# A change to a kernel

A Trainium2 kernel in raw Bass. Each change is traced through the code before it is run; then its result is given, and at the end why.

## The kernel

This version passes the check below. Parts that the changes do not touch are left out, as marked.

~~~python
from contextlib import ExitStack
import numpy as np
import concourse.bass as bass
from concourse import mybir
ALU = mybir.AluOpType
ACT = mybir.ActivationFunctionType
AX_X = mybir.AxisListType.X
F32 = mybir.dt.float32
F32R = mybir.dt.float32r
BF16 = mybir.dt.bfloat16
P = 128
BATCH, SEQ, DM = 4, 1024, 128
TILES = SEQ // P
HALF = 512
HALVES = SEQ // HALF
TPH = HALF // P
STATES = 16
DT_RANK = 8
HEADS, HD = 16, 64
PAIRS = HEADS // 2
EXPERTS = 32
# ... lines 22 to 24 left out
SPLITS = PAIRS + 1
UNITS = EXPERTS * HALVES
HG_BUFS = 4
DOWN_LAG = 3
EPS = 1e-5
SCALE = HD ** -0.5
# ... lines 31 to 33 left out
C_B_IN, C_CONV_B, C_B_D1, C_B_D2, C_D, C_THETA, C_SIGN = range(7)
C_ALOG = 7
C_B1 = C_ALOG + STATES
C_QK = C_B1 + EXPERTS
NCOLS = C_QK + 4 * PAIRS
# ... lines 39 to 43 left out
QUARTER = P // 4
# ... lines 45 to 50 left out
def cuts(t):
    w = width(t)
    return [(k, min(k + HALF, w)) for k in range(0, w, HALF)]
def group_at(t):
    return t if t < TILES else TILES + 2 * (t - TILES)
PT_STEP = (TPH - 1, TILES - 1)
PT_BLOCKS = tuple(PT_STEP[c] * (TPH - 1) + TPH * (c + 1) for c in range(HALVES))
PV_ALL = TPH + TILES
PV_FIRST = (0, TPH)
def pv_place(c, j):
# ... lines 61 to 68 stand in the diff
PV_NEW_AT, PV_OLD_AT = (11, 12), (1, 3, 5, 7)
# ... lines 70 to 90 stand in the diff
            return (where or ctx).enter_context(nc.sbuf_tensor(name, shape, dt))
        def sem(name):
            return ctx.enter_context(nc.semaphore(name))
        ident = sb("ident", [P, P])
        row_masks = sb("row_masks", [P, HALF], BF16)
        fold32 = sb("fold32", [96, 32])
# ... lines 97 to 102 left out
        cols = sb("cols", [P, NCOLS])
        cos_t = sb("cos_t", [P, SEQ])
        sin_t = sb("sin_t", [P, SEQ])
# ... lines 106 to 138 left out
        k_low = [[sb(f"k_low{i}{h}", [P, SEQ], F32R) for h in range(2)] for i in range(2)]
# ... lines 140 to 157 left out
        state = sb("state", [P, 2, SEQ], F32, m_ctx)
        cs = sb("cs", [P, 2, SEQ], F32, m_ctx)
        g_tok = sb("g_tok", [P, TILES, P], F32, m_ctx)
        gT = sb("gT", [P, SEQ], F32, m_ctx)
        m_ctx.close()
        a_ctx = ExitStack()
# ... lines 164 to 172 stand in the diff
        k_high = [[sb(f"k_high{i}{h}", [P, SEQ], F32R, a_ctx) for h in range(2)] for i in range(2)]
        probs = sb("probs", [P, 2, SEQ], F32, a_ctx)
        probsT = [sb(f"probsT{c}", [P, 2, PT_BLOCKS[c], P], F32, a_ctx) for c in range(HALVES)]
        least = sb("least", [P, UNITS_A], F32, a_ctx)
        row_sums = sb("row_sums", [P, UNITS_A], F32, a_ctx)
        inverse = sb("inverse", [P, UNITS_A], F32, a_ctx)
        inverse_wide = sb("inverse_wide", [P, HALF], F32, a_ctx)
        factors = sb("factors", [P, HALF], F32, a_ctx)
# ... lines 181 to 215 left out
        sin_raw = sb("sin_raw", [P, SEQ], F32, s_ctx)
        s_ctx.close()
        ps = ctx.enter_context(nc.psum_tensor("ps", [P, 8, HALF], F32))
# ... lines 219 to 221 left out
        CTX_BANK, X_BANK = 6, 7
        passed, part_done, weights_in = sem("passed"), sem("part_done"), sem("weights_in")
        p_setup, v_setup, a_setup = sem("p_setup"), sem("v_setup"), sem("a_setup")
        first_in = sem("first_in")
        x_in = sem("x_in")
        v_step = sem("v_step")
        p_step = sem("p_step")
        a_step = sem("a_step")
        ms_ready, ms_plus, rstd_ready = sem("ms_ready"), sem("ms_plus"), sem("rstd_ready")
        partial_ready, global_sum = sem("partial_ready"), sem("global_sum")
        a_out, a_taken = sem("a_out"), sem("a_taken")
        v_out, v_taken = sem("v_out"), sem("v_taken")
        tok_ready, v_norm, yg_ready = sem("tok_ready"), sem("v_norm"), sem("yg_ready")
        bc_out, bc_ready, delta_ready = sem("bc_out"), sem("bc_ready"), sem("delta_ready")
        b_bcast, c_bcast, c_taken = sem("b_bcast"), sem("c_bcast"), sem("c_taken")
        decay_ready, bx_ready, scanned, cs_ready, cs_used = (
            sem("decay_ready"), sem("bx_ready"), sem("scanned"), sem("cs_ready"), sem("cs_used"))
        w_pair_in = [sem(f"w_pair_in{i}") for i in range(2)]
# ... lines 240 to 246 stand in the diff
        pv_out, inverted, inv_ready, ctx_ready = sem("pv_out"), sem("inverted"), sem("inv_ready"), sem("ctx_ready")
        acc_ready, resid_ready = sem("acc_ready"), sem("resid_ready")
        w12_in = [sem(f"w12_in{i}") for i in range(SLOTS)]
        router_out, aff_asked, aff_ready = sem("router_out"), sem("aff_asked"), sem("aff_ready")
        hid_out, hid_ready, gate_out, hg_ready, down_done = (
            sem("hid_out"), sem("hid_ready"), sem("gate_out"), sem("hg_ready"), sem("down_done"))
        an_split, hg_high_ready, hg_low_ready = sem("an_split"), sem("hg_high_ready"), sem("hg_low_ready")
        w12_high_ready, w12_split = sem("w12_high_ready"), sem("w12_split")
        gates_ready, g3_ready = sem("gates_ready"), sem("g3_ready")
        moe_taken, y_stored = sem("moe_taken"), sem("y_stored")
# ... lines 257 to 263 left out
        class Steps:
            def __init__(self, eng, s, base=0):
                self.eng, self.s, self.base, self.n = eng, s, base, 0
            def did(self, made):
                made.then_inc(self.s, 1)
                self.n += 1
            def wait(self):
                self.eng.wait_ge(self.s, self.base + self.n)
            def link(self, made):
                self.did(made)
# ... lines 274 to 279 stand in the diff
            eng.wait_ge(part_done, ENGINES * k)
            eng.sem_inc(passed, 1)
        R_CONV, R_GATED, R_BOTH, R_NEXT, R_NEXT_ALL, R_OUT = range(6)
        RSTDS = 6
        def root_at(b, k):
            return 2 + b * RSTDS + k + 1
# ... lines 286 to 299 left out
        def _(sp):
# ... lines 301 to 303 left out
            for dst, src in first_loads:
                sp.dma_start(dst, src).then_inc(first_in, 16)
            load_x(0)
            for dst, src in loads:
                sp.dma_start(dst, src).then_inc(weights_in, 16)
            part_end(sp, 1)
            with sp.Fori(0, BATCH) as b:
# ... lines 311 to 328 stand in the diff
                with sp.Fori(1, EXPERTS // SLOTS) as r:
                    for k in range(SLOTS):
                        sp.wait_ge(w12_split, b * EXPERTS + (r - 1) * SLOTS + k + 1)
                        sp.sem_inc(passed, 1)
                        sp.dma_start(w12[k][:, :, :], ins["w12"][bass.ds(r * SLOTS + k, 1), :, :, :].rearrange(
                            "o p s n -> p (o s) n")).then_inc(w12_in[k], 16)
                sp.wait_ge(v_taken, V_OUTS * (b + 1) + 2)
                sp.dma_start(out[bass.ds(b, 1), :, :].rearrange("o (i p) d -> p (o i) d", p=P), acc[:, :, :]
                             ).then_inc(y_stored, 16)
                part_end(sp, PARTS * b + 4)
            sp.wait_ge(x_in, 16 * (BATCH + 1))
            sp.wait_ge(y_stored, 16 * (BATCH + 1))
        def pool_copy(pool, dst, src):
            return pool.tensor_scalar(dst, src, 1.0, 0.0, ALU.mult, ALU.add)
        P_STEPS = 3
        @block.gpsimd
        def _(pool):
            for s, c in CREDITS:
                pool.sem_inc(s, c)
# ... lines 348 to 353 left out
            for i in range(2):
                pool.memset(k_low[i][0][HD:P, :].bitcast(F32), 0.0).then_inc(p_setup, 1)
            pool.wait_ge(p_setup, 3)
            for i in range(2):
                pool.memset(k_low[i][1][0:HD, :].bitcast(F32), 0.0).then_inc(p_setup, 1)
            pool.wait_ge(p_setup, 5)
            part_end(pool, 1)
            def inverse_root(at, n, eps=EPS):
                pool.wait_ge(ms_ready, at)
                pool.sem_inc(passed, 1)
                pool.tensor_scalar(ms[:, 0:n], ms[:, 0:n], eps, None, ALU.add).then_inc(ms_plus, 1)
                pool.wait_ge(ms_plus, at)
# ... lines 366 to 368 left out
            with pool.Fori(0, BATCH) as b:
# ... lines 370 to 375 left out
                pool.sem_inc(passed, 1)
                with pool.Fori(0, STATES // 2) as r:
                    for k in range(2):
# ... lines 379 to 382 left out
                        pool.tensor_tensor(cs[:, k, :], state[:, k, :], c_rows[:, k, :], ALU.mult).then_inc(cs_ready, 1)
# ... lines 384 to 388 left out
                pool.tensor_tensor(acc[:, :, :], xa[:, :, :], o_b_r.unsqueeze(1).broadcast_to((P, TILES, P)),
                                   ALU.add).then_inc(acc_ready, 1)
                def split_pair(s, turn_of, par, used):
                    pool.wait_ge(w_pair_in[par], 16 * (b * (SPLITS // 2 + (1 - par)) + turn_of + 1))
                    if used is not None:
                        pool.wait_ge(x_out, X_ALL * b + used)
                    pool.sem_inc(passed, 1)
                    pool_copy(pool, w_pair_high[par][:, :, :], w_pair[par][:, :, :]).then_inc(w_pair_high_ready, 1)
                    pool.wait_ge(w_pair_high_ready, SPLITS * b + s + 1)
                    pool.tensor_tensor(w_pair_low[par][:, :, :], w_pair[par][:, :, :],
                                       w_pair_high[par][:, :, :].bitcast(F32), ALU.subtract).then_inc(w_pair_split, 1)
                    pool.wait_ge(w_pair_split, SPLITS * b + s + 1)
                def widen(n, c, read):
                    pool.wait_ge(inverted, 2 * n + c + 1 + 2)
                    if read is not None:
                        pool.wait_ge(x_out, X_ALL * b + read + 1)
                    pool.sem_inc(passed, 1)
                    pool_copy(pool, inverse_wide[:, :].rearrange("p (t d) -> p t d", d=HD),
                              inverse[:, TILES * c:TILES * (c + 1)].unsqueeze(2).broadcast_to((P, TILES, HD))
                              ).then_inc(inv_ready, 1)
# ... lines 409 to 435 stand in the diff
                    inverse_root(root_at(b, R_NEXT_ALL), 1)
                    pool.wait_ge(rstd_ready, root_at(b, R_NEXT_ALL))
                def step(p, par, first):
                    n = b * PAIRS + p
                    if not first:
                        widen(n - 1, 1, x_at(p, "proj", 0, False, False) - 2)
                    prepare(p + 1, 1 - par, lambda k: x_at(p, "proj", k, first, False),
                            lambda: widen(n, 0, None if first else x_at(p, "old", 0, False, False)))
                split_pair(0, 0, 0, None)
# ... lines 445 to 451 stand in the diff
                        p = 2 * r + 1 + k
                        step(p, 1 - k, False)
                        split_pair(p + 2, r + 1 + k, 1 - k, x_at(p, "proj", 0, False, False))
                n = b * PAIRS + PAIRS - 1
                widen(n - 1, 1, x_at(PAIRS - 1, "old", 0, False, True) - 2)
                input_roots()
                widen(n, 0, x_at(PAIRS - 1, "old", 0, False, True))
                widen(n, 1, x_at(PAIRS - 1, "own", 0, False, True))
# ... lines 460 to 467 left out
                pool.sem_inc(passed, 1)
                with pool.Fori(0, EXPERTS // SLOTS) as r:
                    for k in range(SLOTS):
# ... lines 471 to 473 left out
                        pool.sem_inc(passed, 1)
                        pool_copy(pool, w12_high[k][:, :, :], w12[k][:, :, :]).then_inc(w12_high_ready, 1)
# ... lines 476 to 480 left out
        def _(act):
            act.wait_ge(first_in, 16 * len(first_loads))
            act.activation(exp_a[:, :], cols[:, C_ALOG:C_ALOG + STATES], ACT.Exp).then_inc(a_setup, 1)
            act.wait_ge(v_setup, V_ANGLES)
            act.activation(sin_raw[:, :], turns[:, 0, :], ACT.Sin).then_inc(a_setup, 1)
            act.activation(cos_t[:, :], turns[:, 1, :], ACT.Sin).then_inc(a_setup, 1)
            part_end(act, 1)
            def input_projection(at, normed):
                act.wait_ge(v_norm, normed)
                for c in range(2):
                    act.wait_ge(a_out, at + c + 1)
                    act.activation(xnT_m[:, c * HALF:(c + 1) * HALF], ps[:, c, :], ACT.Identity, bias=x_shift[:, :],
                                   scale=x_scale[:, :]).then_inc(a_taken, 1)
                for c in range(2):
                    act.wait_ge(a_out, at + 2 + c + 1)
                    act.activation(hpad[:, 1 + c * HALF:1 + (c + 1) * HALF], ps[:, c, :], ACT.Identity,
                                   bias=cols[:, C_B_IN:C_B_IN + 1]).then_inc(a_taken, 1)
            input_projection(0, 1)
            with act.Fori(0, BATCH) as b:
                def take(k, n, dst, func, bias=0.0, scale=1.0):
                    act.wait_ge(a_out, b * A_OUTS + k + 1)
                    act.activation(dst, ps[0:n, k % 2, :], func, bias=bias, scale=scale).then_inc(a_taken, 1)
# ... lines 503 to 510 left out
                act.activation(h_act[:, :], hc[:, :], ACT.Silu, bias=nmb[:, 0:1], scale=rstd[:, 0:1]).then_inc(a_step, 1)
# ... lines 512 to 520 left out
                act.activation(z_abs[:, :], z_abs[:, :], ACT.Exp, scale=-1.0).then_inc(a_step, 1)
                act.wait_ge(a_step, A_STEPS * b + 5)
                act.activation(sp_log[:, :], z_abs[:, :], ACT.Ln, bias=1.0).then_inc(a_step, 1)
                act.sem_inc(passed, 1)
# ... lines 525 to 529 left out
                act.sem_inc(passed, 1)
                with act.Fori(0, STATES // 2) as r:
                    for k in range(2):
                        n = b * STATES + 2 * r + k
                        act.wait_ge(scanned, n + 2)
                        act.activation(banks(0), delta[:, :], ACT.Exp,
                                       scale=neg_a[:, bass.ds(2 * r + k, 1)]).then_inc(decay_ready, 1)
                        act.wait_ge(c_bcast, n + 1)
                        act.wait_ge(cs_ready, n + 1)
                        act.activation(c_rows[:, k, :], banks(4), ACT.Copy).then_inc(c_taken, 1)
                for c in range(2):
                    take(12 + c, P, gT[:, c * HALF:(c + 1) * HALF], ACT.Identity)
                part_end(act, PARTS * b + 2)
                for c in range(2):
                    take(14 + c, P, xnT[:, c * HALF:(c + 1) * HALF], ACT.Identity)
                act.wait_ge(a_taken, b * A_OUTS + 16 + 2)
                act.activation(xn_high[:, :], xnT[:, :], ACT.Copy).then_inc(xn_high_ready, 1)
# ... lines 547 to 554 stand in the diff
                        act.wait_ge(inverted, 2 * n + t // TILES + 1)
                    act.activation(probs[:, t % 2, 0:width(t)], banks(2 * (t % 2))[:, 0:width(t)], ACT.Exp,
                                   bias=least[:, t:t + 1], scale=-1.0, accum_out=row_sums[:, t:t + 1]).then_inc(e_done, 1)
                def keep_turned(n, t):
                    i, h = unit(t)
                    c, first = divmod(i, TPH)
                    for k, (k0, k1) in enumerate(cuts(t)):
# ... lines 562 to 564 left out
                        at = PT_STEP[c] * first
                        dst = probsT[c][:, h, at + k0 // P:at + k1 // P, :].rearrange("p j q -> p (j q)")
                        act.activation(dst, ps[:, T_BANK + g % 2, 0:k1 - k0], ACT.Copy).then_inc(t_taken, 1)
                def keep_factors(n, c, x):
                    act.wait_ge(x_out, X_ALL * b + x + 1)
                    act.wait_ge(ctx_ready, 2 * n + c + 1)
                    act.activation(factors[:, :], ps[:, X_BANK, :], ACT.Copy).then_inc(x_taken, 1)
                def step(p, par, first, last):
                    n = b * PAIRS + p
                    for t in range(UNITS_A):
                        exponentials(n, t)
                        if t == SPREAD_AT[1] and not first:
                            keep_factors(n - 1, 1, x_at(p, "old", 0, first, last))
                        if t == SPREAD_AT[0]:
                            keep_factors(n, 0, x_at(p, "own", 0, first, last))
                        if t in HIGH_AT and not last:
                            high(n + 1, 1 - par, *HIGH_AT[t])
                        if t > 0:
                            keep_turned(n, t - 1)
                        elif not first:
                            keep_turned(n - 1, UNITS_A - 1)
# ... lines 586 to 599 left out
                act.activation(an_high[:, :], anT[:, :], ACT.Copy).then_inc(a_step, 1)
# ... lines 601 to 603 left out
                def gelu(e, c):
# ... lines 605 to 607 left out
                    act.sem_inc(passed, 1)
                    act.activation(hid[:, c, :], ps[:, c, :], ACT.Gelu,
                                   bias=cols[:, bass.ds(C_B1 + e, 1)]).then_inc(hid_ready, 1)
                def high_of_hg(e, buf, c):
# ... lines 612 to 614 left out
                    act.activation(hg_high[:, buf, :], hg[:, buf, :], ACT.Copy).then_inc(hg_high_ready, 1)
                act.sem_inc(passed, 1)
# ... lines 617 to 634 left out
                for c in range(2):
                    act.activation(moeT[:, c * HALF:(c + 1) * HALF], ps[:, 4 + c, :], ACT.Identity).then_inc(moe_taken, 1)
                part_end(act, PARTS * b + 4)
        @block.vector
        def _(dve):
# ... lines 640 to 645 left out
            for k in range(2):
# ... lines 647 to 651 left out
                if k:
                    slink(dve.tensor_scalar(turns[:, k, :], turns[:, k, :], float(np.pi / 2), None, ALU.add))
                slink(dve.tensor_scalar(turns[:, k, :], turns[:, k, :], PI_BELOW, -PI_BELOW, ALU.min, ALU.max))
            assert su.n == V_ANGLES, su.n
            dve.wait_ge(weights_in, ALL_IN)
            dve.memset(row_masks[:, 0:HALF - P], 0.0)
            dve.tensor_scalar(row_masks[:, HALF - P:HALF], masks32[:, 0, :], -1.0, None, ALU.mult)
            dve.tensor_copy(fold[:, :], fold32[:, :])
            dve.tensor_scalar(diag_d[:, :], ident[:, :], cols[:, C_D:C_D + 1], None, ALU.mult)
# ... lines 661 to 667 stand in the diff
                dve.wait_ge(rstd_ready, at)
            def moments(src, n):
                for i in range(n):
                    st.did(dve.bn_stats(stats[:, i, :], src(i)))
                st.wait()
                dve.sem_inc(passed, 1)
# ... lines 674 to 686 left out
            def input_norm(phase, i, at, made_before, bank):
# ... lines 688 to 691 left out
                elif phase == 1:
                    dve.wait_ge(rstd_ready, at)
                    normed(x0, lambda t: xin[:, t, :], signal_last(tok_ready))
                    dve.wait_ge(tok_ready, made_before + 1)
                elif phase == 2:
# ... lines 697 to 699 left out
                    dve.sem_inc(passed, 1)
                    st.link(dve.bn_aggr(mv[:, 0, :], stats[:, 0:2, :].rearrange("p a b -> p (a b)")))
                    st.link(dve.tensor_copy(partial[:, 0:1], mv[:, 0, 0:1]))
                    dve.scalar_tensor_tensor(partial[:, 1:2], mv[:, 0, 0:1], mv[:, 0, 0:1], mv[:, 0, 1:2], ALU.mult,
                                             ALU.add).then_inc(partial_ready, 1)
                elif phase == 3:
# ... lines 706 to 708 left out
                    dve.tensor_tensor(ms[:, 0:1], glob[:, 1:2], glob[:, 2:3], ALU.add).then_inc(ms_ready, 1)
                else:
                    dve.wait_ge(rstd_ready, at + 1)
# ... lines 712 to 718 left out
            with dve.Fori(0, BATCH) as b:
# ... lines 720 to 724 left out
                dve.sem_inc(passed, 1)
                st.link(dve.bn_aggr(mv[:, 0, :], stats[:, 0:2, :].rearrange("p a b -> p (a b)")))
                root(root_at(b, R_CONV), dve.tensor_copy(ms[:, 0:1], mv[:, 0, 1:2]))
                dve.tensor_scalar(nmb[:, 0:1], mv[:, 0, 0:1], rstd[:, 0:1], -1.0, ALU.mult, ALU.mult).then_inc(v_norm, 1)
# ... lines 729 to 742 left out
                dve.tensor_tensor(du[:, :], delta[:, :], h_act[:, :], ALU.mult).then_inc(delta_ready, 1)
                dve.wait_ge(delta_ready, b + 1)
                def drive(n, k):
                    dve.wait_ge(b_bcast, n + 1)
                    dve.wait_ge(scanned, n + 1)
                    dve.tensor_tensor(bx[:, k, :], du[:, :], banks(2), ALU.mult).then_inc(bx_ready, 1)
# ... lines 749 to 764 left out
                dve.tensor_tensor(hc[:, :], banks(6), gate[:, :], ALU.mult).then_inc(yg_ready, 1)
# ... lines 766 to 770 left out
                for c in range(2):
                    dve.wait_ge(v_out, V_OUTS * b + 3 + c)
                    dve.wait_ge(p_step, P_STEPS * b + 2)
                    part = both(resid[:, TPH * c:TPH * (c + 1), :])
                    dve.tensor_tensor(part, part, ps[:, 2 + c, :], ALU.add).then_inc(v_taken, 1)
                part_end(dve, PARTS * b + 2)
                moments(lambda i: resid[:, i, :], TILES)
                root(root_at(b, R_BOTH), dve.tensor_scalar(ms[:, :], mv[:, :, 1], 1.0 + EPS, EPS * EPS, ALU.mult, ALU.add))
                for i in range(TILES):
                    st.did(dve.tensor_scalar(xa[:, i, :], resid[:, i, :], mv[:, i, 0:1], rstd[:, i:i + 1],
                                             ALU.subtract, ALU.mult))
                st.wait()
                made = dve.tensor_tensor(xa[:, :, :], xa[:, :, :], gamma1_r.unsqueeze(1).broadcast_to((P, TILES, P)),
                                         ALU.mult)
# ... lines 785 to 798 stand in the diff
                        vals[par][:, TPH * c:TPH * (c + 1), :, :].rearrange("p i h d -> p i (h d)"),
                        ps[:, bank, :].rearrange("p (i n) -> p i n", i=TPH),
                        v_b[:, bass.ds(P * s, P)].unsqueeze(1).broadcast_to((P, TPH, P)), ALU.add
# ... lines 802 to 809 stand in the diff
                    bank = 2 * (t % 2)
                    dve.wait_ge(s_out, UNITS_A * n + t + 1)
                    if t < TILES:
                        scores = ps[:, bank, 0:width(t)]
                        dve.sem_inc(passed, 1)
                        dve.tensor_tensor_reduce(scores, scores, row_masks[:, HALF - width(t):HALF], 1.0, HIGHEST,
                                                 ALU.add, ALU.min, least[:, t:t + 1]).then_inc(least_ready, 1)
                    else:
                        scores = banks(bank)[:, 0:width(t)]
                        own = scores[:, width(t) - P:width(t)]
                        dve.tensor_tensor(own, own, row_masks[:, HALF - P:HALF], ALU.add).then_inc(s_masked, 1)
# ... lines 821 to 826 left out
                def scale(n, c, x):
                    dve.wait_ge(x_taken, X_ALL * b + x + 1)
                    dve.wait_ge(pv_out, PV_ALL * n + (TPH, PV_ALL)[c] + PV_ALL)
                    dve.tensor_tensor(ctxT[:, :], ps[:, CTX_BANK, :], factors[:, :], ALU.mult).then_inc(ctx_ready, 1)
                def add_output(c, x):
                    dve.wait_ge(x_out, X_ALL * b + x + 1)
                    dve.wait_ge(x_taken, X_ALL * b + x)
                    dve.wait_ge(acc_ready, b + 1)
                    part = both(acc[:, TPH * c:TPH * (c + 1), :])
                    dve.tensor_tensor(part, part, ps[:, X_BANK, :], ALU.add).then_inc(x_taken, 1)
                def step(p, par, first, last):
                    n = b * PAIRS + p
# ... lines 839 to 846 stand in the diff
                            add_output(1, at("old", 1))
                        if t in V_AT and not last:
                            values(p + 1, 1 - par, at("vals", V_AT.index(t)), V_AT.index(t), X_BANK)
                        if t == SPREAD_AT[0] + 1:
                            scale(n, 0, at("own", 0))
                        if t == OUTPUT_AT[0]:
                            add_output(0, at("own", 1))
                        if t in LOW_AT and not last:
                            low(n + 1, 1 - par, LOW_AT[t])
                        if t == 1 and not first:
                            invert(n - 1, 1)
                        if t == TILES + 1:
                            invert(n, 0)
                        if last and t in NORM_AT:
                            input_norm(NORM_AT.index(t), b + 1, root_at(b, R_NEXT), 3 * b + 2, 1)
                        if t + 2 < UNITS_A:
# ... lines 863 to 872 stand in the diff
                    smallest(b * PAIRS, t)
                step(0, 0, True, False)
                with dve.Fori(0, PAIRS // 2 - 1) as r:
                    for k in range(2):
                        step(2 * r + 1 + k, 1 - k, False, False)
                step(PAIRS - 1, 1, False, True)
                invert(b * PAIRS + PAIRS - 1, 1)
                scale(b * PAIRS + PAIRS - 1, 1, X_ALL - 2)
                add_output(1, X_ALL - 1)
                dve.wait_ge(x_taken, X_ALL * (b + 1))
# ... lines 883 to 904 left out
                dve.sem_inc(passed, 1)
# ... lines 906 to 924 left out
                def gated(e, buf, c):
# ... lines 926 to 929 left out
                    dve.tensor_tensor(hg[:, buf, :], hid[:, c, :], ps[:, 2 + c, :], ALU.mult).then_inc(hg_ready, 1)
# ... lines 931 to 944 left out
                for c in range(2):
                    dve.wait_ge(v_out, V_OUTS * b + 5 + c)
                    dve.wait_ge(resid_ready, b + 1)
                    sl = slice(TPH * c, TPH * (c + 1))
# ... lines 949 to 952 left out
        def _(pe):
            part_end(pe, 1)
            def global_sums(i, bank):
                pe.wait_ge(partial_ready, i + 1)
                pe.matmul(ps[:, bank, 0:2], mean_of[:, :], partial[:, :], start=True, stop=True).then_inc(global_sum, 1)
# ... lines 958 to 963 left out
            def parts_product(o, w_high, w_low, x_high, x_low, first, last):
                pe.matmul(o, w_high, x_high, start=first, stop=False, skip_group_check=True)
                pe.matmul(o, w_high, x_low, start=False, stop=False, skip_group_check=True)
                return pe.matmul(o, w_low, x_high, start=False, stop=last, skip_group_check=True)
            def input_projection(at, made):
                pe.wait_ge(tok_ready, made)
                for c in range(2):
                    pe.wait_ge(a_taken, at + c + 1)
                    turn(lambda i: x0[:, TPH * c + i, :], c).then_inc(a_out, 1)
                pe.wait_ge(a_taken, at + 2 + 2)
# ... lines 974 to 977 left out
            with pe.Fori(0, BATCH) as b:
# ... lines 979 to 1005 left out
                pe.sem_inc(passed, 1)
# ... lines 1007 to 1054 left out
                    made.then_inc(v_out, 1)
                part_end(pe, PARTS * b + 2)
                pe.wait_ge(tok_ready, 3 * b + 2)
                for c in range(2):
                    a_bank(14 + c)
                    turn(lambda i: xa[:, TPH * c + i, :], c).then_inc(a_out, 1)
# ... lines 1061 to 1069 stand in the diff
                        at = TPH * c + i
                        made = pe.matmul(ps[:, bank, i * P:(i + 1) * P], xnT[:, at * P:(at + 1) * P],
                                         v_w[:, bass.ds(P * s, P)], start=True, stop=True)
                    made.then_inc(x_out, 1)
                def scores(n, par, t):
                    i, h = unit(t)
                    if t == 0:
                        pe.wait_ge(high_a, 4 * n + 4 + 4)
                        pe.wait_ge(high_p, 2 * n + 2 + 2)
                        pe.wait_ge(low_d, 2 * n + 2 + 2)
                        pe.wait_ge(low_p, 2 * n + 2 + 2)
# ... lines 1081 to 1096 left out
                def weigh_values(n, par, c, js):
# ... lines 1098 to 1100 left out
                    for j in js:
                        place, at = pv_place(c, j)
# ... lines 1103 to 1113 left out
                def output(n, p, c):
                    pe.wait_ge(ctx_ready, 2 * n + c + 1 + 1)
                    for i in range(TPH):
                        made = pe.matmul(ps[:, X_BANK, i * P:(i + 1) * P], ctxT[:, i * P:(i + 1) * P],
                                         o_w[:, bass.ds(p, 1), :].rearrange("p o n -> p (o n)"), start=True, stop=True)
                    made.then_inc(x_out, 1)
                def step(p, par, first, last):
                    n = b * PAIRS + p
# ... lines 1122 to 1132 stand in the diff
                        if t == OUTPUT_AT[1] and not first:
                            bank_free(at("old", 1))
                            output(n - 1, p - 1, 1)
                        if t in V_AT and not last:
                            bank_free(at("vals", V_AT.index(t)))
                            values(p + 1, V_AT.index(t), X_BANK)
                        if t == SPREAD_AT[0]:
                            bank_free(at("own", 0))
                            spread_inverses(n, 0)
                        if t == OUTPUT_AT[0]:
                            bank_free(at("own", 1))
                            output(n, p, 0)
                        if t in PV_OLD_AT and not first:
                            weigh_values(n - 1, 1 - par, 1, parts(TILES, PV_OLD_AT, t))
                        if t in PV_NEW_AT:
                            weigh_values(n, par, 0, parts(TPH, PV_NEW_AT, t))
                        if t > 0:
                            turn_probs(n, t - 1)
                        elif not first:
                            turn_probs(n - 1, UNITS_A - 1)
                        if last and t == SUM_SLOT:
                            global_sums(b + 1, 1)
                        if t + 2 < UNITS_A:
                            scores(n, par, t + 2)
# ... lines 1157 to 1169 stand in the diff
                with pe.Fori(0, PAIRS // 2 - 1) as r:
                    for k in range(2):
                        step(2 * r + 1 + k, 1 - k, False, False)
                step(PAIRS - 1, 1, False, True)
                n = b * PAIRS + PAIRS - 1
                turn_probs(n, UNITS_A - 1)
# ... lines 1176 to 1206 left out
                def down(e, slot, c):
                    k = HALVES * (b * EXPERTS + e) + c
                    buf = (HALVES * slot + c) % HG_BUFS
                    pe.wait_ge(hg_low_ready, k + 1 + HG_BUFS)
                    parts_product(ps[:, 4 + c, :], w12_high[slot][:, 1, :], w12_low[slot][:, 1, :], hg_high[:, buf, :],
                                  hg_low[:, buf, :], False, False).then_inc(down_done, 1)
# ... lines 1213 to 1256 left out
def kernel(**inputs):
# ... lines 1258 to 1263 left out
    cols = np.zeros((P, NCOLS), f32)
    cols[:, C_B_IN], cols[:, C_CONV_B], cols[:, C_B_D2], cols[:, C_D] = m["b_in"], m["conv_b"], m["b_d2"], m["D"]
    cols[:DT_RANK, C_B_D1] = m["b_d1"]
    cols[:, C_THETA] = np.tile(f["theta"], P // f["theta"].shape[0])
# ... lines 1268 to 1271 left out
    swapped = np.concatenate([np.arange(1, HD, 2), np.arange(0, HD, 2)])
    pick = [np.concatenate([HD * h + o for h in range(HEADS)]) for o in (order, swapped)]
    w_pairs = np.zeros((PAIRS, P, 4, P), f32)
# ... lines 1275 to 1287 left out
    arrays = dict(
# ... lines 1289 to 1291 left out
        w_pairs=np.concatenate([w_pairs, w_pairs[:1]]), v_w=f["v_w"], v_b=f["v_b"][None], o_w=f["o_w"].reshape(PAIRS, P, DM).transpose(1, 0, 2),
# ... lines 1293 to 1296 left out
    ins = {k[3:]: nc.dram_tensor(k, v.shape, mybir.dt.from_np(v.dtype), kind="ExternalInput").ap()
# ... lines 1298 to 1302 left out
~~~

## The check

Each version is built for the chip and then run in the instruction-level simulator with its race detector on. The run must end, and the outputs must be finite and agree with the reference within bounds. A version can fail by a data race, a semaphore race, a deadlock, NaN or inf, wrong values, a read of memory that it has not written, or a refusal by the build. The simulator fills memory that was never written with NaN and refuses most reads of bytes that still belong to an earlier tile.

## Change 1, to the kernel above

~~~diff
--- before.py
+++ after.py
@@ -61,8 +61,10 @@
     first = max(j - TPH * c, 0)
     at = PT_STEP[c] * first + j
     return slice(at, PT_STEP[c] * (TPH - 1) + j + 1, PT_STEP[c]), P * first
-X_ALL = 14 * PAIRS
-X_PAIR = 14
+X_PAIR = 10
+X_ALL = X_PAIR * PAIRS
+PROLOGUE_X = 6
+PROJ_AT = (0, 2, 4, 6)
 PROLOGUE_BANK = (7, 4, 5, 6)
 V_AT = (9, 10)
 SPREAD_AT, OUTPUT_AT = (12, 8), (14, 11)
@@ -70,21 +72,19 @@
 NORM_AT = (0, 1, 2, 4, 6)
 SUM_SLOT = 3
 HIGH_AT = {5: (0, 0), 6: (0, 1), 9: (1, 0), 10: (1, 1)}
-LOW_AT = {7: 0, 8: 1}
+LOW_AT = {11: 0, 12: 1}
 def parts(n, slots, t):
     each = n // len(slots)
     return tuple(range(each * slots.index(t), each * (slots.index(t) + 1)))
-def proj_bank(k):
-    return 3 if k in (1, 3, 5) else 7
 def x_at(p, kind, k, first, last):
-    base = X_PAIR * p + 8
+    base = X_PAIR * p + PROLOGUE_X - 2
     if kind == "proj":
         return base + k + (2 if first else 0)
     if kind == "old":
-        return base + (k if last else (8, 11)[k])
+        return base + (k if last else (4, 7)[k])
     if kind == "vals":
-        return base + k + (10 if first else 9)
-    return base + k + (2 if last else 12)
+        return base + k + (6 if first else 5)
+    return base + k + (2 if last else 8)
 def program(nc, ins, out):
     with ExitStack() as ctx:
         def sb(name, shape, dt=F32, where=None):
@@ -164,9 +164,9 @@
         xnT = sb("xnT", [P, SEQ], F32, a_ctx)
         xn_high = sb("xn_high", [P, SEQ], F32R, a_ctx)
         xn_low = sb("xn_low", [P, SEQ], F32R, a_ctx)
-        w_pair_high = [sb(f"w_pair_high{i}", [P, 4, P], F32R, a_ctx) for i in range(2)]
-        w_pair_low = [sb(f"w_pair_low{i}", [P, 4, P], F32R, a_ctx) for i in range(2)]
-        w_pair = [sb(f"w_pair{i}", [P, 4, P], F32, a_ctx) for i in range(2)]
+        w_pair_high = [sb(f"w_pair_high{i}", [P, 2, P], F32R, a_ctx) for i in range(2)]
+        w_pair_low = [sb(f"w_pair_low{i}", [P, 2, P], F32R, a_ctx) for i in range(2)]
+        w_pair = [sb(f"w_pair{i}", [P, 2, P], F32, a_ctx) for i in range(2)]
         turned = sb("turned", [P, 2, 2, HALF], F32, a_ctx)
         roped = sb("roped", [P, 2, SEQ], F32, a_ctx)
         q_split = [[sb(f"q_split{i}{h}", [P, SEQ], F32R, a_ctx) for h in range(2)] for i in range(2)]
@@ -240,7 +240,7 @@
         xn_high_ready, xn_split = sem("xn_high_ready"), sem("xn_split")
         w_pair_high_ready, w_pair_split = sem("w_pair_high_ready"), sem("w_pair_split")
         x_out, x_taken = sem("x_out"), sem("x_taken")
-        roped_ready, high_a, high_p = sem("roped_ready"), sem("high_a"), sem("high_p")
+        swapped, roped_ready, high_a, high_p = sem("swapped"), sem("roped_ready"), sem("high_a"), sem("high_p")
         low_p, low_d = sem("low_p"), sem("low_d")
         s_out, s_masked, least_ready, e_done = sem("s_out"), sem("s_masked"), sem("least_ready"), sem("e_done")
         t_out, t_taken = sem("t_out"), sem("t_taken")
@@ -274,6 +274,7 @@
                 self.wait()
         PARTS, V_ANGLES, V_FIRST, V_STEPS, V_OUTS, A_OUTS, A_STEPS = 3, 14, 23, 118, 6, 20, 7
         GATE_BANK = 6
+        DMA_ALL = 16 * (P // QUARTER)
         def part_end(eng, k):
             eng.sem_inc(passed, 1)
             eng.drain().then_inc(part_done, 1)
@@ -311,18 +312,33 @@
                 part_end(sp, PARTS * b + 2)
                 load_x(b + 1)
                 def load_pair(pair, buf):
-                    sp.dma_start(w_pair[buf][:, :, :], ins["w_pairs"][bass.ds(pair, 1), :, :, :].rearrange(
+                    sp.dma_start(w_pair[buf][:, :, :], ins["w_pairs"][bass.ds(pair, 1), :, 0::2, :].rearrange(
                         "o p s n -> p (o s) n")).then_inc(w_pair_in[buf], 16)
                 load_pair(0, 0)
                 load_pair(1, 1)
+                def swap(p, x_of):
+                    n = b * PAIRS + p
+                    for g in range(4):
+                        j, c = divmod(g, 2)
+                        sp.wait_ge(x_taken, X_ALL * b + x_of(g) + 1)
+                        sp.wait_ge(high_a, 4 * n + 2 + 2 * j)
+                        sp.wait_ge((low_p, low_d)[j], 2 * n + 2)
+                        sp.wait_ge(high_p, 2 * n + 2)
+                        sp.sem_inc(passed, 1)
+                        for to in range(0, P, QUARTER):
+                            at = to ^ QUARTER
+                            sp.dma_start(roped[to:to + QUARTER, j, c * HALF:(c + 1) * HALF],
+                                         turned[at:at + QUARTER, 1, g % 2, :]).then_inc(swapped, 16)
+                def step(p, buf, first):
+                    sp.wait_ge(w_pair_split, SPLITS * b + p + 1)
+                    sp.sem_inc(passed, 1)
+                    load_pair(p + 2, buf)
+                    swap(p + 1, lambda g: x_at(p, "proj", g, first, False))
+                swap(0, lambda g: g)
+                step(0, 0, True)
                 with sp.Fori(0, PAIRS // 2 - 1) as r:
                     for k in range(2):
-                        sp.wait_ge(w_pair_split, SPLITS * b + 2 * r + k + 1)
-                        sp.sem_inc(passed, 1)
-                        load_pair(2 * r + 2 + k, k)
-                sp.wait_ge(w_pair_split, SPLITS * b + PAIRS - 1)
-                sp.sem_inc(passed, 1)
-                load_pair(PAIRS, 0)
+                        step(2 * r + 1 + k, 1 - k, False)
                 part_end(sp, PARTS * b + 3)
                 for k in range(SLOTS):
                     sp.dma_start(w12[k][:, :, :], ins["w12"][k, :, :, :]).then_inc(w12_in[k], 16)
@@ -409,27 +425,29 @@
                     pool.wait_ge(inv_ready, 2 * n + c + 1)
                 def prepare(p, par, x_of, between):
                     n = b * PAIRS + p
-                    for g in range(4):
-                        k, c = divmod(g, 2)
-                        pool.wait_ge(x_taken, X_ALL * b + x_of(2 * g + 1) + 1)
-                        pool.wait_ge(high_a, 4 * n + 2 + 2 * k)
-                        pool.wait_ge((low_d, low_p)[k], 2 * n + 2)
-                        pool.wait_ge(high_p, 2 * n + 2)
-                        pool.tensor_tensor(roped[:, k, c * HALF:(c + 1) * HALF], turned[:, 0, g % 2, :],
-                                           turned[:, 1, g % 2, :], ALU.add).then_inc(roped_ready, 1)
-                    between()
-                    pool.wait_ge(roped_ready, 4 * n + 4 + 2)
+                    def add(g):
+                        j, c = divmod(g, 2)
+                        pool.wait_ge(swapped, DMA_ALL * (4 * n + g + 1))
+                        part = roped[:, j, c * HALF:(c + 1) * HALF]
+                        pool.sem_inc(passed, 1)
+                        pool.tensor_tensor(part, turned[:, 0, g % 2, :], part, ALU.add).then_inc(roped_ready, 1)
+                    add(0)
+                    add(1)
+                    pool.wait_ge(roped_ready, 4 * n + 2 + 2)
                     for h in range(2):
                         own, other = slice(HD * h, HD * h + HD), slice(HD - HD * h, P - HD * h)
                         pool.sem_inc(passed, 1)
-                        pool_copy(pool, k_high[par][h][other, :], roped[own, 1, :]).then_inc(high_p, 1)
+                        pool_copy(pool, k_high[par][h][other, :], roped[own, 0, :]).then_inc(high_p, 1)
                         pool.wait_ge(high_p, 2 * n + h + 1 + 2)
                     for h in range(2):
                         own = slice(HD * h, HD * h + HD)
-                        pool.wait_ge(high_a, 4 * n + 2 + h + 1 + 4)
-                        pool.tensor_tensor(k_low[par][h][own, :], roped[own, 1, :], k_high[par][h][own, :].bitcast(F32),
+                        pool.wait_ge(high_a, 4 * n + h + 1 + 4)
+                        pool.tensor_tensor(k_low[par][h][own, :], roped[own, 0, :], k_high[par][h][own, :].bitcast(F32),
                                            ALU.subtract).then_inc(low_p, 1)
                         pool.wait_ge(low_p, 2 * n + h + 1 + 2)
+                    add(2)
+                    add(3)
+                    between()
                 def input_roots():
                     inverse_root(root_at(b, R_NEXT), TILES)
                     pool.wait_ge(rstd_ready, root_at(b, R_NEXT))
@@ -445,7 +463,7 @@
                 split_pair(1, 0, 1, None)
                 prepare(0, 0, lambda k: k, lambda: None)
                 step(0, 0, True)
-                split_pair(2, 1, 0, 8)
+                split_pair(2, 1, 0, 4)
                 pool.sem_inc(passed, 1)
                 with pool.Fori(0, PAIRS // 2 - 1) as r:
                     for k in range(2):
@@ -547,8 +565,8 @@
                 def high(n, par, k, h):
                     own = slice(HD * h, HD * h + HD)
                     act.wait_ge(roped_ready, 4 * n + 2 * k + 2 + 2)
-                    act.activation((q_split, k_high)[k][par][h][own, :], roped[own, k, :], ACT.Copy,
-                                   scale=(-SCALE, 1.0)[k]).then_inc(high_a, 1)
+                    act.activation((k_high, q_split)[k][par][h][own, :], roped[own, k, :], ACT.Copy,
+                                   scale=(1.0, -SCALE)[k]).then_inc(high_a, 1)
                 def exponentials(n, t):
                     act.wait_ge(least_ready, UNITS_A * n + t + 1)
                     if t in (0, TILES):
@@ -661,7 +679,7 @@
             dve.wait_ge(a_setup, 1)
             dve.tensor_scalar(neg_a[:, :], exp_a[:, :], -1.0, None, ALU.mult)
             dve.wait_ge(a_setup, 2)
-            dve.tensor_scalar(sin_t[:, :], sin_raw[:, :], cols[:, C_SIGN:C_SIGN + 1], None, ALU.mult)
+            dve.tensor_scalar(sin_t[:, :], sin_raw[:, :], cols[:, C_SIGN:C_SIGN + 1], -1.0, ALU.mult, ALU.mult)
             part_end(dve, 1)
             def root(at, made):
                 made.then_inc(ms_ready, 1)
@@ -785,14 +803,16 @@
                 made.then_inc(tok_ready, 1)
                 dve.wait_ge(xn_high_ready, b + 1)
                 dve.tensor_tensor(xn_low[:, :], xnT[:, :], xn_high[:, :].bitcast(F32), ALU.subtract).then_inc(xn_split, 1)
-                def turned_of(n, s, x, k, bank):
-                    j, c = 2 * (k // 4) + k % 2, k // 2 % 2
+                def turned_of(n, s, x, g, bank):
+                    j, c = divmod(g, 2)
                     sl = slice(c * HALF, (c + 1) * HALF)
                     dve.wait_ge(x_out, X_ALL * b + x + 1)
-                    dve.wait_ge(roped_ready, 4 * n + k // 2 + 1)
-                    dve.scalar_tensor_tensor(turned[:, k % 2, k // 2 % 2, :], ps[:, bank, :],
-                                             cols[:, bass.ds(C_QK + 4 * s + j, 1)], (cos_t, sin_t)[k % 2][:, sl],
-                                             ALU.add, ALU.mult).then_inc(x_taken, 1)
+                    dve.wait_ge(roped_ready, 4 * n + g + 1)
+                    for i, table in enumerate((cos_t, sin_t)):
+                        made = dve.scalar_tensor_tensor(turned[:, i, g % 2, :], ps[:, bank, :],
+                                                        cols[:, bass.ds(C_QK + 4 * s + 2 * (1 - j), 1)], table[:, sl],
+                                                        ALU.add, ALU.mult)
+                    made.then_inc(x_taken, 1)
                 def values(s, par, x, c, bank):
                     dve.wait_ge(x_out, X_ALL * b + x + 1)
                     dve.tensor_tensor(
@@ -802,8 +822,8 @@
                         ).then_inc(x_taken, 1)
                 def low(n, par, h):
                     own, other = slice(HD * h, HD * h + HD), slice(HD - HD * h, P - HD * h)
-                    dve.wait_ge(high_a, 4 * n + h + 1 + 4)
-                    dve.scalar_tensor_tensor(q_split[par][h][other, :], roped[own, 0, :], -SCALE,
+                    dve.wait_ge(high_a, 4 * n + 2 + h + 1 + 4)
+                    dve.scalar_tensor_tensor(q_split[par][h][other, :], roped[own, 1, :], -SCALE,
                                              q_split[par][h][own, :].bitcast(F32), ALU.mult, ALU.subtract
                                              ).then_inc(low_d, 1)
                 def smallest(n, t):
@@ -839,8 +859,9 @@
                     def at(kind, k):
                         return x_at(p, kind, k, first, last)
                     for t in range(UNITS_A):
-                        if t < 8 and not last:
-                            turned_of(n + 1, p + 1, at("proj", t), t, proj_bank(t))
+                        if t in PROJ_AT and not last:
+                            g = PROJ_AT.index(t)
+                            turned_of(n + 1, p + 1, at("proj", g), g, X_BANK)
                         if t == SPREAD_AT[1] + 1 and not first:
                             scale(n - 1, 1, at("old", 0))
                         if t == OUTPUT_AT[1] and not first:
@@ -863,10 +884,10 @@
                             smallest(n, t + 2)
                         elif not last:
                             smallest(n + 1, t + 2 - UNITS_A)
-                for k in range(8):
-                    turned_of(b * PAIRS, 0, k, k, PROLOGUE_BANK[k % 4])
-                for c in range(2):
-                    values(0, 0, 8 + c, c, PROLOGUE_BANK[(8 + c) % 4])
+                for g in range(4):
+                    turned_of(b * PAIRS, 0, g, g, PROLOGUE_BANK[g])
+                for c in range(2):
+                    values(0, 0, 4 + c, c, PROLOGUE_BANK[c])
                 for h in range(2):
                     low(b * PAIRS, 0, h)
                 for t in range(2):
@@ -1061,9 +1082,9 @@
                 pe.wait_ge(xn_split, b + 1)
                 def bank_free(x):
                     pe.wait_ge(x_taken, X_ALL * b + x)
-                def project(k, par, bank):
-                    j, c = 2 * (k // 4) + k % 2, k // 2 % 2
-                    parts_product(ps[:, bank, :], w_pair_high[par][:, j, :], w_pair_low[par][:, j, :],
+                def project(g, par, bank):
+                    j, c = divmod(g, 2)
+                    parts_product(ps[:, bank, :], w_pair_high[par][:, 1 - j, :], w_pair_low[par][:, 1 - j, :],
                                   cut(xn_high, c), cut(xn_low, c), True, True).then_inc(x_out, 1)
                 def values(s, c, bank):
                     for i in range(TPH):
@@ -1122,11 +1143,12 @@
                     def at(kind, k):
                         return x_at(p, kind, k, first, last)
                     for t in range(UNITS_A):
-                        if t < 8 and not last:
-                            if t == 0:
+                        if t in PROJ_AT and not last:
+                            g = PROJ_AT.index(t)
+                            if g == 0:
                                 pe.wait_ge(w_pair_split, SPLITS * b + p + 2)
-                            bank_free(at("proj", t) - (1 if 0 < t < 7 else 0))
-                            project(t, 1 - par, proj_bank(t))
+                            bank_free(at("proj", g))
+                            project(g, 1 - par, X_BANK)
                         if t == SPREAD_AT[1] and not first:
                             bank_free(at("old", 0))
                             spread_inverses(n - 1, 1)
@@ -1157,13 +1179,11 @@
                         elif not last:
                             scores(n + 1, 1 - par, t + 2 - UNITS_A)
                 pe.wait_ge(w_pair_split, SPLITS * b + 1)
-                for x in range(10):
-                    if x >= 4:
-                        bank_free(x - 3)
-                    if x < 8:
-                        project(x, 0, PROLOGUE_BANK[x % 4])
-                    else:
-                        values(0, x - 8, PROLOGUE_BANK[x % 4])
+                for g in range(4):
+                    project(g, 0, PROLOGUE_BANK[g])
+                for c in range(2):
+                    bank_free(c + 1)
+                    values(0, c, PROLOGUE_BANK[c])
                 for t in range(2):
                     scores(b * PAIRS, 0, t)
                 step(0, 0, True, False)
~~~

### Trace

1. The hunks in order.
- Constants: `X_PAIR` 14 to 10, `X_ALL` 80, `PROLOGUE_X` 6, `PROJ_AT`, `LOW_AT` moved to slots 11 and 12, `x_at` rebased.
- Tiles: `w_pair*` shrink from 4 to 2 weight planes.
- Semaphores: new `swapped`, new `DMA_ALL = 16 * 4 = 64`.
- SP: pair loads take planes `0::2`; new `swap` moves `turned[.,1]` across 32-partition blocks into `roped`; loads go into `step`.
- Pool: `prepare` adds in place in `roped`, with k first and then q.
- ACT: `high` swaps its k/q order.
- DVE: `sin_t` negated; `turned_of` makes both products from one bank; `low` reads plane 1; prologue shortened.
- PE: `project` uses four projections on `X_BANK`; prologue shortened.

2. Numbering of x. The prologue gives indices 0..5. For p=0, base is 4: proj 6..9 (slots 0,2,4,6), vals 10,11 (9,10), own 12,13 (12,14). For p=1, base is 14: proj 14..17, old 18 (slot 8), vals 19,20, old 21 (slot 11), own 22,23. For p=7, base is 74: old 74,75, own 76,77, then the tail `X_ALL - 2` = 78 and 79. The total of 80 matches `X_ALL`. This closes.

3. PSUM banks. Prologue projections take 7,4,5,6, and the values take 7 and 4 after `bank_free(1)` and `bank_free(2)`. Step 0 starts with `bank_free(6)`, by which time all six are drained. Later projections use bank 7 only, each behind `bank_free(at("proj", g))`, which counts every earlier drain. No bank conflict arises here.

4. Math of the swap. Destination block `to` receives source `to ^ 32`, so heads of 64 exchange their even and odd halves. The product is now made at the source partition, where the sign is opposite, and `sin_t` carries an extra -1.0. With theta tiled down the partitions, the angle agrees between the halves if the period is 32; theta's length is not printed. Plane `1 - j` makes j=0 the k plane and j=1 the q plane. The columns `C_QK + 4 * s + 2 * (1 - j)` agree, as do `(k_high, q_split)` and `low` on plane 1. This is consistent.

5. Does the DMA overwrite `roped` while pair n-1 still needs it? The credits read from PE's waits are 4 on `high_a` and 2 on each of `high_p`, `low_p`, `low_d`. For j=0, `high_a >= 4n+2` means both k highs of n-1 are done. For j=1, 4n+4 covers the q highs. `low_p >= 2n+2` and `low_d >= 2n+2` cover the low readers, and `high_p >= 2n+2` covers the Pool copies. No overwrite race.

6. Pair weights. SP `step(0)` waits for split 1 and loads pair 2 into buffer 0. The loop runs p=1..6 with buffer `1 - k`, ending with pair 8 in buffer 0. `w_pairs` has nine entries. `split_pair(2, 1, 0, 4)` waits for four projections of pair 0, the last readers of buffer 0. These counts fit.

7. Can the new order deadlock? Pool needs g=0 and g=1 (slots 0, 2), then `high_a` for k (ACT slots 5, 6), then g=2 and g=3 (slots 4, 6), then `between`, which needs `inverted` from DVE slot 9. DVE slot 6 needs only add(1), and ACT's q highs at 9 and 10 follow add(3). SP needs only `x_taken` and events of pair n-1. No cycle appears in the printed lines.

8. Is `swapped` a safe counter? SP issues four DMAs per g, each with `.then_inc(swapped, 16)`, all into one semaphore. Pool reads after `pool.wait_ge(swapped, DMA_ALL * (4 * n + g + 1))`. For b=0, p=0, add(0) waits for 64 and add(1) for 128. The threshold is safe only if g=1's DMAs cannot contribute before g=0's have all landed.

9. What holds back g=1? SP waits for `x_taken >= 2`, `high_a >= 2`, `low_p >= 2` and `high_p >= 2`; the last three are met by credits. It never waits for `swapped` or `roped_ready`. `x_taken` reaches 2 after DVE `turned_of(g=1)`, which waits for `roped_ready >= 2`. ACT's `high` waits for `4 * n + 2 * k + 2 + 2`, so `roped_ready` carries a credit of 2 and this too is met with no add done. So SP may issue g=1's four DMAs with g=0's still in flight.

10. Could the general case close it? For g+1, DVE waits for `roped_ready >= 4n+g+2`, which with credit 2 means 4n+g adds, the last being add(g-1). It does not include add(g), which would prove that g's DMAs had landed. At n=3, g=2, DMAs of g=3 need only add(1) of that pair. The window of two is open throughout, not only in the prologue.

11. Does the shared SP queue rescue the count? The Trainium skill's DMA page says completion is not FIFO per issuing engine: up to 16 engines finish independently, and a strongly ordered increment is ordered only against writes of its own engine. It also warns that two DMAs in flight sharing one semaphore can let a lower threshold pass early. A 32-partition transfer divides over 16 engines, so fast engines can post increments for g=1 while a slow one still owes its share of g=0. For example, 60 increments from g=0 plus 4 from g=1 meet the wait for 64.

12. Consequence. `add(0)` can then read a `roped[:, 0, 0:512]` block whose data has not landed, and write it in place beside the arriving DMA. Its completion also frees `turned[:, 1, 0, :]`, which the late DMA may still read. Both hazards come from the ambiguous wait. Four DMAs of a single g sharing the counter would be harmless, since the wait asks for all four; it is the next g's increments that break it.

13. Contrast with some other DMA counters: `w_pair_in[buf]` and `w12_in[k]` are one per buffer, and `first_in` and `weights_in` are waited at their totals. None of these printed waits takes an intermediate value with a later DMA's increments outstanding on the same semaphore. `swapped` is the odd one.

14. Remaining places. `turned_of` increments only on its second instruction. DVE is a strict FIFO, both instructions write separate planes, and the consumers wait past the second. The 32-partition SBUF copies step partitions in dim 0 only and cast nothing, so HWDGE may carry them. SBUF shrinks.

15. Weighing. Numbering, banks, overwrites and progress all close. The fault is the wait on `swapped`: increments of the next swap can meet it, with no wait ordering them after it, already at the first two swaps of the prologue. The data hazard on `roped` is its result, so the forecast is a semaphore race, reported at or near `add(0)` of the first pair.

Verdict before the run: it fails with a semaphore race (chance of passing: 10 in 100).

### Result

The version failed with a semaphore race.

~~~text
SemaphoreRace: Pool (I-676) waits for semaphore $142 swapped >= 64, which can be met by SP (I-123) (incremented it to 16), SP (I-124) (incremented it to 32), SP (I-125) (incremented it to 48), SP (I-126) (incremented it to 64) and also by SP (I-126) (incremented it to 64), SP (I-134) (incremented it to 80), SP (I-135) (incremented it to 96), SP (I-136) (incremented it to 112): on hardware the wait may pass after either.
~~~

## Trying a fix

Steps 8 to 11 found it: Pool's `swapped >= 64` in `add(0)` counts SP I-123 to I-126, yet I-126 with I-134 to I-136 of the next swap also supplies 64. Two swaps may be in flight, so each parity of `g` needs its own semaphore.

~~~diff
--- before.py
+++ after.py
@@ -241,5 +241,6 @@
         w_pair_high_ready, w_pair_split = sem("w_pair_high_ready"), sem("w_pair_split")
         x_out, x_taken = sem("x_out"), sem("x_taken")
-        swapped, roped_ready, high_a, high_p = sem("swapped"), sem("roped_ready"), sem("high_a"), sem("high_p")
+        swapped = [sem(f"swapped{i}") for i in range(2)]
+        roped_ready, high_a, high_p = sem("roped_ready"), sem("high_a"), sem("high_p")
         low_p, low_d = sem("low_p"), sem("low_d")
         s_out, s_masked, least_ready, e_done = sem("s_out"), sem("s_masked"), sem("least_ready"), sem("e_done")
@@ -329,5 +330,5 @@
                             at = to ^ QUARTER
                             sp.dma_start(roped[to:to + QUARTER, j, c * HALF:(c + 1) * HALF],
-                                         turned[at:at + QUARTER, 1, g % 2, :]).then_inc(swapped, 16)
+                                         turned[at:at + QUARTER, 1, g % 2, :]).then_inc(swapped[g % 2], 16)
                 def step(p, buf, first):
                     sp.wait_ge(w_pair_split, SPLITS * b + p + 1)
@@ -428,5 +429,5 @@
                     def add(g):
                         j, c = divmod(g, 2)
-                        pool.wait_ge(swapped, DMA_ALL * (4 * n + g + 1))
+                        pool.wait_ge(swapped[g % 2], DMA_ALL * (2 * n + g // 2 + 1))
                         part = roped[:, j, c * HALF:(c + 1) * HALF]
                         pool.sem_inc(passed, 1)
~~~

Each semaphore gains 128 per pair, and each wait now asks for every increment so far issued on it. The next use of that parity, also across pairs, follows `add(g)` through `roped_ready`, `turned_of` and `x_taken`, so its increments come after the wait. One more semaphore is needed. The remaining risk is a second fault hidden by the early stop, such as a left-out credit or the length of theta; the printed waits show none. Chance of passing: 85 in 100.

The patched version passed the check.

The run confirms that, with one semaphore for each parity of `g`, the check finds no further fault; the patched version was not run on a chip. The patch cures the fault: two swaps may still be in flight, each wait asks for all the increments issued so far on its semaphore, and nothing of the change is taken back. It costs one more semaphore. The printed lines show no other place to mend.

## Why change 1 failed

The rule comes from the message and the Trainium skill's DMA page: a wait is ambiguous if a later DMA's increment, ordered neither after the wait nor after the increments that the wait counts, can help to meet it. By that page a chip is exposed too, since `add(0)` could read a block that has not landed. Before the change no DMA stood between DVE and Pool: `prepare` read both halves of `turned` directly, behind `x_taken`.

The trace in hindsight. The forecast was right, and one step goes too far. Step 10 says that the window is open throughout, but it is open only between the swaps of one pair. From g=3 to g=0 of the next pair it is closed: DVE runs `low` before that `turned_of`, `low` waits for the q highs on `high_a`, and those wait on `roped_ready` for `add(3)`. Steps 8, 9 and 11 decided it and hold, as does step 10 within a pair. Steps 5, 9 and 10 infer the credits from printed offsets, because `CREDITS` is left out. Step 4 leaves theta's length open. The patched version keeps the sign, the numbering and the order of work of steps 2, 4 and 7, and its pass bears them out in the simulator.

To carry over. When a change adds DMAs that share one counting semaphore, find the wait that holds back the next group. If that group's increments are ordered neither after the consumer's wait nor after the increments that this wait counts, the counter is ambiguous even on a single issuing queue whose DMAs spread over several engines.
